# A change to a kernel

A Trainium2 kernel in raw Bass. Each change is traced through the code before it is run; then its result is given, and at the end why.

## The inputs

From the reference program:

~~~python
kernel_name = 'mk_conv_attn_hybrid_d2_conv_nchw256_r2_79b051'
~~~

The reference program's inputs, by name, type and shape:

~~~text
x: float32 [16, 128, 32, 32]
L0_conv_dw0_w: float32 [128, 1, 3, 3]
L0_conv_dw0_bn: float32 [4, 128]
L0_conv_ffn0_w1: float32 [256, 128]
L0_conv_ffn0_bn1: float32 [4, 256]
L0_conv_ffn0_w2: float32 [128, 256]
L0_conv_ffn0_bn2: float32 [4, 128]
L0_conv_qkv_w: float32 [4, 64, 32]
L0_conv_qkv_bn: float32 [4, 4, 64]
L0_conv_qdw_w: float32 [64, 1, 5, 5]
L0_conv_qdw_bn: float32 [4, 64]
L0_conv_attn_bias: float32 [4, 49]
L0_conv_proj_w: float32 [128, 128]
L0_conv_proj_bn: float32 [4, 128]
L0_conv_dw1_w: float32 [128, 1, 3, 3]
L0_conv_dw1_bn: float32 [4, 128]
L0_conv_ffn1_w1: float32 [256, 128]
L0_conv_ffn1_bn1: float32 [4, 256]
L0_conv_ffn1_w2: float32 [128, 256]
L0_conv_ffn1_bn2: float32 [4, 128]
L1_attn_ln_gamma: float32 [128]
L1_attn_ln_beta: float32 [128]
L1_attn_Wq: float32 [128, 128]
L1_attn_bq: float32 [128]
L1_attn_Wk: float32 [128, 128]
L1_attn_bk: float32 [128]
L1_attn_Wv: float32 [128, 128]
L1_attn_bv: float32 [128]
L1_attn_Wpos: float32 [128, 128]
L1_attn_u_bias: float32 [4, 32]
L1_attn_v_bias: float32 [4, 32]
L1_attn_Wout: float32 [128, 128]
L1_attn_bout: float32 [128]
L1_ffn_Wg: float32 [128, 8]
L1_ffn_bg: float32 [8]
L1_ffn_W1: float32 [8, 128, 512]
L1_ffn_b1: float32 [8, 512]
L1_ffn_W2: float32 [8, 512, 128]
L1_ffn_b2: float32 [8, 128]
~~~

## The kernel

This version passes the check below. Parts that the changes do not touch are left out, as marked.

~~~python
from contextlib import ExitStack
import numpy as np
import concourse.bass as bass
from concourse import mybir
F32 = mybir.dt.float32
F32R = mybir.dt.float32r
ALU = mybir.AluOpType
ACT = mybir.ActivationFunctionType
AX = mybir.AxisListType
C = 128
T = 1024
P = 128
TT = T // P
HALF = 512
# ... lines 15 to 17 left out
class Chain:
    def __init__(self, sem, per):
        self.sem, self.per = sem, per
    def begin(self, eng, n):
        self.eng, self.base, self.k = eng, n * self.per, 0
    def step(self, instruction):
        instruction.then_inc(self.sem, 1)
        self.k += 1
        self.eng.wait_ge(self.sem, self.base + self.k)
    def end(self):
        assert self.k == self.per, (self.k, self.per)
def flat(ap):
    return ap.rearrange("p a b -> p (a b)")
# ... lines 31 to 52 left out
    NW, NR, NY = 4, 6, 3
    assert NR % NY == 0
    with ExitStack() as ctx:
        def sb(name, shape, dt=F32):
            return ctx.enter_context(nc.sbuf_tensor("exp_" + name, shape, dt))
        def sem(name):
            return ctx.enter_context(nc.semaphore("exp_" + name))
        def psum(name, shape):
            return ctx.enter_context(nc.psum_tensor("exp_" + name, shape, F32))
        ident = sb("ident", [P, P])
        table = sb("table", [1, 2 * BLOCKS], I32)
        weights = [sb(f"weights{k}", [P, WEIGHT_ROW], F32R) for k in range(NW)]
        rows = [sb(f"rows{k}", [P, CUT, ROW]) for k in range(NR)]
# ... lines 66 to 70 left out
        parts = [sb(f"parts{k}", [P, CUT, C]) for k in range(NY)]
# ... lines 72 to 174 left out
            def turn(b):
                pe.wait_ge(rows_loaded[b % NR], 16 * (b // NR + 1))
                if b:
                    pe.wait_ge(x_low, b)
                for t in range(CUT):
                    last = pe.transpose(turn_ps[:, t * P:(t + 1) * P], rows[b % NR][:, t, 0:C], ident[:])
                last.then_inc(x_turned, 1)
# ... lines 182 to 226 left out
def combine_phase(nc, NB, x_dram, parts_dram, out_dram, ident_dram):
    with ExitStack() as ctx:
        def sb(name, shape, dt=F32):
            return ctx.enter_context(nc.sbuf_tensor("sum_" + name, shape, dt))
        def sem(name):
            return ctx.enter_context(nc.semaphore("sum_" + name))
        ident = sb("ident", [P, P])
        NX = 4
        x = [sb(f"x{b}", [P, T]) for b in range(NX)]
        part = [[sb(f"part{b}_{k}", [P, T]) for k in range(2)] for b in range(NX)]
# ... lines 237 to 240 left out
        added, turned, ready = sem("added"), sem("turned"), sem("ready")
# ... lines 242 to 283 left out
HEADS = 4
DH = C // HEADS
# ... lines 286 to 288 left out
WIDE = T + P
RING = 8
ROWS = 4
# ... lines 292 to 294 left out
ROUTE_AT, STATS_AT, OFFSET_AT, NORMED_AT, GATES_AT, POWER_AT, PLACES_AT, ROUTE_END = 9, 10, 15, 18, 22, 24, 25, 28
# ... lines 296 to 299 left out
        def sb(name, shape, dt=F32):
            return ctx.enter_context(nc.sbuf_tensor("proj_" + name, shape, dt))
        def sem(name):
            return ctx.enter_context(nc.semaphore("proj_" + name))
# ... lines 304 to 307 left out
        ident = sb("ident", [P, P])
# ... lines 309 to 311 left out
        bias = sb("bias", [P, 2])
# ... lines 313 to 315 left out
        rstd, offset = ([sb(f"{s}{b}", [P, TT]) for b in range(2)] for s in ("rstd", "offset"))
# ... lines 317 to 322 left out
        loaded, const_set, fold_step, setup_ps, setup_done = (
            sem(s) for s in ("loaded", "const_set", "fold_step", "setup_ps", "setup_done"))
# ... lines 325 to 544 left out
def attention_phase(nc, NB, x_dram, y_dram, q_dram, k_dram, v_dram, beta, w_qkv, bv, u_bias, v_bias, pos_t, w_out, b_out,
                    ident_dram, waves_dram, heads_dram, skew_dram, rows_dram, table_dram, wg, bg, lower_dram, before_dram, route_dram):
    SCALE = 1.0 / float(np.sqrt(C))
    STEPS_TABLE, UPTO, REGIONS, NUMBERS = 0, MOST_BLOCKS, MOST_BLOCKS + E * E, MOST_BLOCKS + E * E + E
    assert NB % 2 == 0 and NB >= 4 and NB * T == TOKENS
    with ExitStack() as ctx:
        def sb(name, shape, dt=F32):
            return ctx.enter_context(nc.sbuf_tensor("att_" + name, shape, dt))
        def sem(name):
            return ctx.enter_context(nc.semaphore("att_" + name))
        def psum(name, shape):
            return ctx.enter_context(nc.psum_tensor("att_" + name, shape, F32))
        ident = sb("ident", [P, P])
# ... lines 558 to 566 left out
        rows = [sb(f"rows{j}", [P, WIDE]) for j in range(ROWS)]
# ... lines 568 to 577 left out
        before, ones = sb("before", [P, P]), sb("ones", [P, P])
# ... lines 579 to 586 left out
        place = [sb(f"place{k}", [P, TT], U32) for k in range(2)]
        z = sb("z", [P, T])
        stats = sb("stats", [P, 2 * TT, 3])
        mean, apart, spread, var, rstd, offset = (sb(s, [P, TT]) for s in ("mean", "apart", "spread", "var", "rstd", "offset"))
# ... lines 591 to 600 left out
        expert, first_of, inside, begin = (sb(s, [1, BLOCKS]) for s in ("expert", "first_of", "inside", "begin"))
# ... lines 602 to 607 left out
        consts_set, loaded, fold_step, setup_ps, setup_step, pos_step, pos_stacked = (
            sem(s) for s in ("consts_set", "loaded", "fold_step", "setup_ps", "setup_step", "pos_step", "pos_stacked"))
# ... lines 610 to 626 left out
        def is_first(n):
            return isinstance(n, int) and n == 0
        def is_last(n):
            return isinstance(n, int) and n == NB - 1
# ... lines 631 to 640 left out
        def image_loop(eng, slot):
            def image(n, b):
                for s in range(STEPS):
                    slot(n, b, s)
            image(0, 0)
            with eng.Fori(0, (NB - 2) // 2) as pair:
                image(2 * pair + 1, 1)
                image(2 * pair + 2, 0)
            image(NB - 1, 1)
            for s in range(STEPS, STEPS + ROUTE_END):
                slot(NB - 1, 1, s)
# ... lines 652 to 1086 left out
SIDE = 32
WS = 7
NW = 5
WIN = WS * WS
WINDOWS = NW * NW
SLOTS = (WINDOWS + 1) // 2
PITCH = WS + 2
# ... lines 1094 to 1102 stand in the diff
               proj_dram, bias_dram, group_dram, ident_dram, rows_dram):
    with ExitStack() as ctx:
        def sb(name, shape, dt=F32):
            return ctx.enter_context(nc.sbuf_tensor("conv_" + name, shape, dt))
        def sem(name):
            return ctx.enter_context(nc.semaphore("conv_" + name))
        ident, group = sb("ident", [P, P]), sb("group", [P, P])
# ... lines 1110 to 1116 stand in the diff
        x, xo = sb("x", [P, T]), sb("xo", [P, T])
        stats, squares, parts = sb("stats", [P, 2, 6]), sb("squares", [P, 4]), sb("parts", [P, 2])
        gm, gsq, gshift = (sb(s, [P, 2]) for s in ("gm", "gsq", "gshift"))
        gvar, grstd = sb("gvar", [P, 1]), sb("grstd", [P, 1])
        xp = sb("xp", [P, SIDE + 2, SIDE + 2])
# ... lines 1122 to 1131 stand in the diff
        score = sb("score", [P, SLOTS, HEADS * WIN])
        most, total, recip = (sb(s, [P, SLOTS * HEADS]) for s in ("most", "total", "recip"))
        prob = sb("prob", [P, SLOTS, HEADS, 64])
# ... lines 1135 to 1137 left out
        x3 = sb("x3", [P, SIDE + 2, SIDE + 2])
# ... lines 1139 to 1145 stand in the diff
        loaded, const_set, zeroed, root_ready, fold_step, folded = (
            sem(s) for s in ("loaded", "const_set", "zeroed", "root_ready", "fold_step", "folded"))
        tile_filled = [sem(f"tile{r}_filled") for r in range(NT)]
        tile_used = [sem(f"tile{r}_used") for r in range(NT)]
        x_loaded, moments_ready, gvar_ready, grstd_ready, xp_ready, x1_ready = (
            sem(s) for s in ("x_loaded", "moments_ready", "gvar_ready", "grstd_ready", "xp_ready", "x1_ready"))
        x2_ready, xw_ready, shifted, exps_ready = (
            sem(s) for s in ("x2_ready", "xw_ready", "shifted", "exps_ready"))
# ... lines 1154 to 1156 left out
        moment_chain = Chain(sem("moment_step"), 3)
        group_chain = Chain(sem("group_step"), 3)
# ... lines 1159 to 1172 stand in the diff
        def is_last(n):
# ... lines 1174 to 1195 stand in the diff
            if NB > 3:
                with eng.Fori(1, NB - 2) as n:
                    turn(n)
            if NB > 2:
                turn(NB - 2)
            turn(NB - 1)
            epilogue()
        def bank_cols(j):
            return j // 10 * HALF + j % 10 * WIN
        def col(t, name):
            k = BN.index(name)
            return t[:, k:k + 1]
        def image(t):
            return t[:].rearrange("p (r c) -> p r c", c=SIDE)
        def used(eng, where):
# ... lines 1211 to 1222 stand in the diff
                           (qtaps[:], qtaps_dram), (w_in[:], ffn_in_dram), (w_out[:], ffn_out_dram), (w_qk[:], qk_dram),
                           (w_v[:], v_dram), (w_proj[:], proj_dram), (bias[:], bias_dram)):
                sp.dma_start(to, of).then_inc(loaded, 16)
            sp.dma_start(x[:], x_dram[0]).then_inc(x_loaded, 16)
# ... lines 1227 to 1239 stand in the diff
                if is_first(n):
                    sp.wait_ge(zeroed, ZEROED)
# ... lines 1242 to 1247 stand in the diff
                    turn(n)
# ... lines 1249 to 1266 left out
            def prologue():
                group_root(0)
                group_root(1)
            def turn(n):
                if has_after_next(n):
                    group_root(n + 2)
            image_loop(pool, prologue, turn, lambda: None)
        @block.scalar
        def _(act):
            act.wait_ge(loaded, LOADED)
            act.wait_ge(folded, 1)
            act.wait_ge(zeroed, ZEROED)
            def batch_norm(where, out, source, name, func=ACT.Identity, rows=slice(0, P), last=True):
                ins = act.activation(out, source, func, bias=col(shift, name)[rows, :], scale=col(scale, name)[rows, :])
# ... lines 1281 to 1300 stand in the diff
                    else:
                        act.activation(out[:], tile[at[0]][:], ACT.Identity,
                                       bias=col(shift, f"ffn{number}_out")).then_inc(tile_used[at[0]], 1)
# ... lines 1304 to 1321 stand in the diff
                    for h in range(HEADS):
                        rows = slice(h * DH, (h + 1) * DH)
                        for s, k in ((0, 10), (10, SLOTS - 10)):
# ... lines 1325 to 1331 stand in the diff
                    for low in range(2):
                        rows = slice(64 * low, 64 * low + WIN)
# ... lines 1334 to 1344 stand in the diff
                    filled(act, at)
                    act.activation(flat(probT[:, 8 * j:8 * j + k, :]), tile[at[0]][:, 0:k * P], ACT.Copy).then_inc(tile_used[at[0]], 1)
                for name, out, bn, func in (("A", mixed, "value", ACT.Relu), ("P", projected, "proj", ACT.Identity)):
                    for j, (first, k) in enumerate(((0, 20), (20, WINDOWS - 20))):
# ... lines 1349 to 1351 left out
                        for w, kk in banks:
                            to = out[:, first + w:first + w + kk, :] if name == "P" else out[:, (first + w) * WIN:(first + w + kk) * WIN]
                            source = tile[at[0]][:, bank_cols(w):bank_cols(w) + kk * WIN]
# ... lines 1355 to 1370 stand in the diff
                dve.memset(t, 0.0).then_inc(zeroed, 1)
            dve.wait_ge(loaded, LOADED)
            dve.tensor_scalar(root[:], bnp[:, 3, :], EPS, None, ALU.add).then_inc(fold_step, 1)
            dve.wait_ge(root_ready, 1)
            dve.tensor_tensor(scale[:], bnp[:, 0, :], root[:], ALU.mult).then_inc(fold_step, 1)
            dve.wait_ge(fold_step, 2)
            dve.tensor_tensor(shift[:], bnp[:, 2, :], scale[:], ALU.mult).then_inc(fold_step, 1)
            dve.wait_ge(fold_step, 3)
            dve.tensor_tensor(shift[:], bnp[:, 1, :], shift[:], ALU.subtract).then_inc(fold_step, 1)
            for j, name in enumerate(("dw0", "dw1")):
# ... lines 1381 to 1413 stand in the diff
                chain.end()
            def moments_of(n):
# ... lines 1416 to 1425 left out
                dve.tensor_reduce(parts[:, 0:1], means, AX.X, ALU.add)
# ... lines 1427 to 1433 stand in the diff
                group_chain.step(dve.tensor_tensor(gsq[:, 0:1], gm[:, 0:1], gm[:, 0:1], ALU.mult))
                group_chain.step(dve.tensor_tensor(gsq[:, 1:2], gm[:, 1:2], gsq[:, 0:1], ALU.subtract))
                dve.tensor_scalar(gvar[:], gsq[:, 1:2], EPS, None, ALU.add).then_inc(gvar_ready, 1)
            def group_norm(n):
                dve.wait_ge(grstd_ready, n + 1)
# ... lines 1439 to 1457 stand in the diff
                    k = min(WS, SIDE - row * WS)
                    for first, windows, width in ((0, NW - 1, WS), (NW - 1, 1, SIDE - (NW - 1) * WS)):
                        def cut(t, border):
                            part = t[:, border + row * WS:border + row * WS + k, border + first * WS:border + first * WS + windows * width]
# ... lines 1462 to 1480 stand in the diff
                by_head = score[:].rearrange("p s (h m) -> p (s h) m", h=HEADS)
                for part, tiles in zip(SOFTMAX_HALVES, ((0, 1), (2, 3))):
                    for j in tiles:
                        at = place(n, f"S{j}")
                        filled(dve, at)
                        k = min(4, SLOTS - 4 * j)
                        for s in range(0, k, 2):
                            kk = min(2, k - s)
                            source = tile[at[0]][:, s // 2 * HALF:s // 2 * HALF + kk * HEADS * WIN].rearrange("p (s m) -> p s m", s=kk)
                            ins = dve.scalar_tensor_tensor(score[:, 4 * j + s:4 * j + s + kk, :], source, AT_WINDOW_SCALE,
                                                           bias[:].unsqueeze(1).to_broadcast([P, kk, HEADS * WIN]), ALU.mult, ALU.add)
                        ins.then_inc(tile_used[at[0]], 1)
                    for j in tiles:
                        used(dve, place(n, f"S{j}"))
                    softmax_chain.step(dve.tensor_reduce(most[:, part], by_head[:, part, :], AX.X, ALU.max))
                    dve.tensor_tensor(by_head[:, part, :], by_head[:, part, :], col_bcast(most[:, part], WIN), ALU.subtract).then_inc(shifted, 1)
                if has_after_next(n):
                    group_norm(n + 2)
                weights = prob[:].rearrange("p s h m -> p (s h) m")[:, :, 0:WIN]
                for j, part in enumerate(SOFTMAX_HALVES):
                    dve.wait_ge(exps_ready, 2 * n + j + 1)
                    softmax_chain.step(dve.tensor_reduce(total[:, part], weights[:, part, :], AX.X, ALU.add))
# ... lines 1503 to 1514 stand in the diff
                group_norm(0)
                first_convolution(0)
                moments_of(1)
# ... lines 1518 to 1546 stand in the diff
                    for j, same in enumerate(carried):
# ... lines 1548 to 1564 stand in the diff
                    while count:
                        k = min(count, 10 - slot % 10)
                        last = pe.matmul(to[:, bank_cols(slot):bank_cols(slot) + k * WIN], w, flat(xw[:, first:first + k, :]),
                                         start=slot // 10 not in begun, stop=True, skip_group_check=True)
# ... lines 1569 to 1600 stand in the diff
                    at = place(n, f"S{j}")
# ... lines 1602 to 1611 left out
                for v in range(2):
                    at = place(n, f"V{v}")
                    to = begin(at)
                    for j in range(min(16, WINDOWS - 16 * v)):
                        for low in range(2):
# ... lines 1617 to 1623 stand in the diff
                    at = place(n, f"T{j}")
# ... lines 1625 to 1640 left out
                for j, (first, k) in enumerate(((0, 20), (20, WINDOWS - 20))):
# ... lines 1642 to 1644 left out
                    for w in range(0, k, 10):
                        kk = min(10, k - w)
# ... lines 1647 to 1654 stand in the diff
    place = np.arange(T)[None, :]
# ... lines 1656 to 1658 left out
    before = np.triu(np.ones((P, P)), 1)
# ... lines 1660 to 1668 left out
    index = np.array([[offsets.setdefault((abs(a - c), abs(b - d)), len(offsets)) for c, d in places] for a, b in places])
# ... lines 1670 to 1672 left out
def conv_layout(v):
    def get(name):
        return np.asarray(v["L0_conv_" + name])
    kd, dv = 16, 32
    head_channel = np.arange(C)
    from_x = head_channel % HEADS * DH + head_channel // HEADS
    rows = np.array([[h * DH + c for c in range(kd)] for h in range(HEADS)])
    qkv = get("qkv_w")
    qk = np.zeros((C, 4, C), np.float32)
    for kind in range(2):
# ... lines 1683 to 1686 left out
    value = np.zeros((C, 2, 2, dv), np.float32)
    for h in range(HEADS):
        value[from_x[h * DH:(h + 1) * DH], h % 2, h // 2] = qkv[h, 2 * kd:].T
    bn = np.zeros((C, 4, len(BN)), np.float32)
    bn[:, 3, :] = 1.0
    def put(name, params, at=slice(0, C)):
# ... lines 1693 to 1695 left out
    for number in range(2):
        for j in range(2):
            put(f"ffn{number}_in{j}", get(f"ffn{number}_bn1")[:, j * C:(j + 1) * C])
    qkv_bn, qdw = get("qkv_bn"), get("qdw_w").reshape(HEADS, kd, 25)
    qtaps = np.zeros((C, 25), np.float32)
    for h in range(HEADS):
        put("value", qkv_bn[h, :, 2 * kd:], slice(h * dv, (h + 1) * dv))
        for g in range(2):
            at = rows[h] + g * kd
            put("q", qkv_bn[h, :, :kd], at)
# ... lines 1706 to 1716 stand in the diff
    after_attention = nc.dram_tensor("after_attention", [NB, C, T], F32, kind="Internal").ap()
    expert_rows = nc.dram_tensor("expert_rows", [(E + 1) * REGION, ROW], F32, kind="Internal").ap()
# ... lines 1719 to 1724 left out
    queries = nc.dram_tensor("queries", [NB, 2, C, T], F32, kind="Internal").ap()
    keys = nc.dram_tensor("keys", [NB, 2, C, T], F32, kind="Internal").ap()
    values = nc.dram_tensor("values", [NB, P, T], F32, kind="Internal").ap()
# ... lines 1728 to 1738 left out
    NB = v["x"].shape[0]
# ... lines 1740 to 1758 left out
~~~

## The check

Each version is built for the chip and then run in the instruction-level simulator with its race detector on. The run must end, and the outputs must be finite and agree with the reference within bounds. A version can fail by a data race, a semaphore race, a deadlock, NaN or inf, wrong values, a read of memory that it has not written, or a refusal by the build. The simulator fills memory that was never written with NaN and refuses most reads of bytes that still belong to an earlier tile.

## Change 1, to the kernel above

~~~diff
--- before.py
+++ after.py
@@ -1094,9 +1094,9 @@
 QROW = PITCH * WS
 SLOTS_HALF = 8
 SOFTMAX_HALVES = (slice(0, SLOTS_HALF * HEADS), slice(SLOTS_HALF * HEADS, SLOTS * HEADS))
-QTAPS_PE = 11
+PASSES = 9
 EPS = 1e-5
-BN = ("dw0", "ffn0_in0", "ffn0_in1", "ffn0_out", "q", "k_first", "k_second", "value", "qdw", "proj",
+BN = ("dw0", "ffn0_in0", "ffn0_in1", "ffn0_out", "q", "k_first", "k_second", "value", "qdw", "qdw_quarter0", "qdw_quarter1", "qdw_quarter2", "qdw_quarter3", "proj",
       "dw1", "ffn1_in0", "ffn1_in1", "ffn1_out")
 AT_WINDOW_SCALE = 0.25
 def conv_phase(nc, NB, x_dram, y_dram, bn_dram, taps_dram, qtaps_dram, ffn_in_dram, ffn_out_dram, qk_dram, v_dram,
@@ -1110,7 +1110,7 @@
         bnp = sb("bnp", [P, 4, len(BN)])
         scale, shift, root = (sb(s, [P, len(BN)]) for s in ("scale", "shift", "root"))
         minus_half = sb("minus_half", [P, len(BN)])
-        taps, qtaps = sb("taps", [P, 2, 9]), sb("qtaps", [P, 25])
+        taps, qtaps = sb("taps", [P, 2, 9]), sb("qtaps", [P, PASSES, 4])
         w_in, w_out = sb("w_in", [P, 2, 2 * C]), sb("w_out", [P, 2, 2, C])
         w_qk, w_v, w_proj = sb("w_qk", [P, 4, C]), sb("w_v", [P, 2, 64]), sb("w_proj", [P, C])
         bias = sb("bias", [P, HEADS * WIN])
@@ -1122,10 +1122,12 @@
         x1 = sb("x1", [P, T])
         hidden = sb("hidden", [P, 2, T])
         branch = sb("branch", [P, T])
-        x2 = sb("x2", [P, NW * WS, NW * WS])
+        x2 = sb("x2", [P, T])
         xw = sb("xw", [P, WINDOWS, WIN])
         qp = sb("qp", [P, SLOTS * PITCH + 4, WS + 4])
-        tap_products = sb("tap_products", [P, QTAPS_PE, P])
+        quarter_ident = sb("quarter_ident", [P, DH])
+        tap_products = sb("tap_products", [P, PASSES, 4, DH])
+        stacked = sb("stacked", [P, 4, SLOTS * PITCH + 4, WS + 4])
         q = sb("q", [P, SLOTS * QROW + 2])
         keys = [sb(f"keys{g}", [P, SLOTS, HEADS, WIN]) for g in range(2)]
         values = sb("values", [P, WINDOWS, 2, 64])
@@ -1139,7 +1141,7 @@
         x4 = sb("x4", [P, T])
         y = sb("y", [P, T])
         pad = sb("pad", [P, TT, ROW])
-        zero = [xp[:], x2[:], x3[:], qp[:], q[:, SLOTS * QROW:], keys[0][:], keys[1][:], values[:], prob[:], gshift[:, 1:2]]
+        zero = [xp[:], xw[:], x3[:], stacked[:], qp[:], q[:, SLOTS * QROW:], keys[0][:], keys[1][:], values[:], prob[:], gshift[:, 1:2]]
         ZEROED, LOADED = len(zero) + 2, 11 * 16
         NT = 4
         tile = [ctx.enter_context(nc.psum_tensor(f"conv_tile{r}", [P, 2 * HALF], F32)) for r in range(NT)]
@@ -1159,14 +1161,20 @@
         scales_staged, scales_spread = sem("scales_staged"), sem("scales_spread")
         conv0_chain = Chain(sem("conv0_step"), 8)
         conv1_chain = Chain(sem("conv1_step"), 8)
-        qconv_chain = Chain(sem("qconv_step"), 25 - QTAPS_PE)
+        copied = sem("copied")
         softmax_chain = Chain(sem("softmax_step"), 8)
         block = ctx.enter_context(nc.Block())
-        first_items = ["G", "G1", "F0a", "F0b", "F0c"]
         F0, F1 = ["F0a", "F0b", "F0c"], ["F1a", "F1b", "F1c"]
-        main_items = (["Q", "K0", "K1"] + [f"C{j}" for j in range(4)] + ["G"] + [f"S{j}" for j in range(4)] + ["V0", "V1"]
-                      + F0 + [f"T{j}" for j in range(4)] + ["A0", "A1", "P0", "P1"] + F1)
-        FIRST = len(first_items)
+        C_ITEMS, S_ITEMS, T_ITEMS = ([f"{kind}{j}" for j in range(4)] for kind in "CST")
+        main_items = [*((item, 0) for item in S_ITEMS + ["V0", "V1"]), ("Q", 1), ("G", 2), *((item, -1) for item in F1),
+                      *((item, 0) for item in T_ITEMS + ["A0", "A1", "P0", "P1"]), *((item, 1) for item in ["K0", "K1"] + C_ITEMS),
+                      *((item, 2) for item in F0)]
+        first_items = [("G", 0), ("G", 1), *((item, 0) for item in F0 + ["Q", "K0", "K1"] + C_ITEMS), *((item, 1) for item in F0)]
+        ahead = dict(main_items)
+        order = first_items + [(item, n + k) for n in range(NB + 1) for item, k in main_items
+                               if 0 <= n + k < NB and (item, n + k) not in first_items]
+        number = {use: j for j, use in enumerate(order)}
+        PER_TURN = len(main_items) // NT
         assert len(main_items) % NT == 0
         def is_first(n):
             return isinstance(n, int) and n == 0
@@ -1174,22 +1182,11 @@
             return isinstance(n, int) and n == NB - 1
         def has_after_next(n):
             return not (isinstance(n, int) and n >= NB - 2)
-        def items_of(n):
-            left_out = (F1 if is_first(n) else []) + (F0 if is_last(n) else []) + ([] if has_after_next(n) else ["G"])
-            return [m for m in main_items if m not in left_out]
         def place(n, item):
-            if n is None:
-                at, whole = first_items.index(item), 0
-            elif is_last(n):
-                at, whole = FIRST + sum(len(items_of(m)) for m in range(n)) + items_of(n).index(item), 0
-            else:
-                skipped = 0 if is_first(n) else len(F1)
-                at, whole = FIRST - skipped + items_of(n).index(item), len(main_items) // NT * n
-            return at % NT, whole + at // NT
-        LAST_F1 = FIRST + sum(len(items_of(m)) for m in range(NB))
-        def last_place(item):
-            at = LAST_F1 + F1.index(item)
-            return at % NT, at // NT
+            if isinstance(n, int):
+                return number[item, n] % NT, number[item, n] // NT
+            at = number[item, 1 + ahead[item]]
+            return at % NT, PER_TURN * n + (at // NT - PER_TURN * (1 + ahead[item]))
         def image_loop(eng, prologue, turn, epilogue):
             prologue()
             turn(0)
@@ -1211,12 +1208,6 @@
             eng.wait_ge(tile_used[where[0]], where[1] + 1)
         def filled(eng, where):
             eng.wait_ge(tile_filled[where[0]], where[1] + 1)
-        def prepared(n, item):
-            if item == "G" and isinstance(n, int) and n < 2:
-                return place(None, ("G", "G1")[n])
-            return place(None, item) if is_first(n) else place(n - (2 if item == "G" else 1), item)
-        def last_ffn(n, item):
-            return last_place(item) if is_last(n) else place(n + 1, item)
         @block.sync
         def _(sp):
             for to, of in ((ident[:], ident_dram), (group[:], group_dram), (bnp[:], bn_dram), (taps[:], taps_dram),
@@ -1227,13 +1218,23 @@
             for n in range(1, min(3, NB)):
                 sp.wait_ge(xp_ready, n)
                 sp.dma_start(x[:], x_dram[n]).then_inc(x_loaded, 16)
+            def copies(n):
+                used(sp, place(n, "Q"))
+                for k, offset in enumerate((0, 1, WS + 4, WS + 5)):
+                    for a in range(4):
+                        to = stacked[k * DH:(k + 1) * DH, a, :, :].rearrange("p r c -> p (r c)")
+                        of = flat(qp[a * DH:(a + 1) * DH, :, :])
+                        size = (SLOTS * PITCH + 4) * (WS + 4) - offset
+                        sp.dma_start(to[:, 0:size], of[:, offset:offset + size]).then_inc(copied, 16)
             def store(n):
-                used(sp, last_ffn(n, "F1c"))
+                used(sp, place(n, "F1c"))
                 sp.dma_start(y_dram[n], y[:]).then_inc(stored, 16)
             def turn(n):
                 if not (isinstance(n, int) and n >= NB - 3):
                     sp.wait_ge(xp_ready, n + 3)
                     sp.dma_start(x[:], x_dram[n + 3]).then_inc(x_loaded, 16)
+                if not is_last(n):
+                    copies(n + 1)
                 if not is_first(n):
                     store(n - 1)
                 sp.dma_start(xo[:], x_dram[n]).then_inc(xo_loaded, 16)
@@ -1242,6 +1243,8 @@
                 for k in range(E + 1):
                     region = rows_dram[k * REGION:(k + 1) * REGION, :].rearrange("(n p t) c -> n p (t c)", n=NB, t=TT)
                     sp.dma_start(region[n], pad[:].rearrange("p t c -> p (t c)")).then_inc(padded, 16)
+            sp.wait_ge(zeroed, ZEROED)
+            copies(0)
             turn(0)
             if NB > 4:
                 with sp.Fori(1, NB - 3) as n:
@@ -1281,20 +1284,24 @@
                 if last:
                     ins.then_inc(tile_used[where[0]], 1)
             def into_windows(n):
-                used(act, prepared(n, "F0c"))
+                used(act, place(n, "F0c"))
+                for row in range(NW):
+                    k = min(WS, SIDE - row * WS)
+                    lines = image(branch)[:, row * WS:row * WS + k, :]
+                    inside = lines[:, :, 0:(NW - 1) * WS].rearrange("p r (w c) -> p w r c", w=NW - 1)
+                    act.activation(xw[:, row * NW:row * NW + NW - 1, 0:k * WS].rearrange("p w (r c) -> p w r c", r=k), inside, ACT.Copy)
+                    border = xw[:, row * NW + NW - 1, :].rearrange("p (r c) -> p r c", r=WS)[:, 0:k, 0:SIDE - (NW - 1) * WS]
+                    ins = act.activation(border, lines[:, :, (NW - 1) * WS:], ACT.Copy)
+                ins.then_inc(xw_ready, 1)
+            def keep_branch(n):
                 if not is_first(n):
                     act.wait_ge(x3_ready, n)
-                act.activation(x2[:, 0:SIDE, 0:SIDE], image(branch), ACT.Copy).then_inc(x2_ready, 1)
-                act.wait_ge(x2_ready, n + 1)
-                for row in range(NW):
-                    cut = x2[:, row * WS:(row + 1) * WS, :].rearrange("p r (w c) -> p w r c", w=NW)
-                    ins = act.activation(xw[:, row * NW:(row + 1) * NW, :].rearrange("p w (r c) -> p w r c", r=WS), cut, ACT.Copy)
-                ins.then_inc(xw_ready, 1)
-            def ffn(where, number, out, parts="abc"):
+                act.activation(x2[:], branch[:], ACT.Copy).then_inc(x2_ready, 1)
+            def ffn(n, number, out, parts="abc"):
                 for j, item in enumerate("abc"):
                     if item not in parts:
                         continue
-                    at = where(f"F{number}{item}")
+                    at = place(n, f"F{number}{item}")
                     filled(act, at)
                     if j < 2:
                         batch_norm(at, hidden[:, j, :], tile[at[0]][:], f"ffn{number}_in{j}", ACT.Relu)
@@ -1304,18 +1311,19 @@
             def ffn0(n):
                 if not is_first(n):
                     act.wait_ge(x2_ready, n)
-                ffn(lambda item: prepared(n, item), 0, branch)
-            def ffn1(n, parts):
-                if "c" in parts and not is_first(n):
+                ffn(n, 0, branch)
+            def ffn1(n):
+                if not is_first(n):
                     act.wait_ge(stored, 16 * n)
-                ffn(lambda item: last_ffn(n, item), 1, y, parts)
-            def turn(n):
+                ffn(n, 1, y)
+            def queries(n):
                 at = place(n, "Q")
                 filled(act, at)
                 inside = qp[:, 2:2 + SLOTS * PITCH, 2:2 + WS].rearrange("p (s r) c -> p s r c", r=PITCH)
                 for s, k in ((0, 10), (10, SLOTS - 10)):
                     source = tile[at[0]][:, bank_cols(s):bank_cols(s) + k * WIN].rearrange("p (s r c) -> p s r c", s=k, r=WS)
                     batch_norm(at, inside[:, s:s + k, 0:WS, :], source, "q", last=(s > 0))
+            def keys_of(n):
                 for g in range(2):
                     at = place(n, f"K{g}")
                     filled(act, at)
@@ -1325,7 +1333,20 @@
                             source = tile[at[0]][rows, bank_cols(s):bank_cols(s) + k * WIN].rearrange("p (s m) -> p s m", s=k)
                             batch_norm(at, keys[g][rows, s:s + k, h, :], source, ("k_first", "k_second")[g], rows=rows,
                                        last=(h == HEADS - 1 and s > 0))
-                for v, slots in enumerate((slice(0, SLOTS_HALF), slice(SLOTS_HALF, SLOTS))):
+            def convolved(n):
+                for j in range(4):
+                    at = place(n, f"C{j}")
+                    filled(act, at)
+                    part = slice(4 * j * QROW, min(4 * j + 4, SLOTS) * QROW)
+                    act.activation(q[:, part], tile[at[0]][:, 0:part.stop - part.start], ACT.Identity,
+                                   bias=col(shift, "qdw")).then_inc(tile_used[at[0]], 1)
+            def exponentials(n, v):
+                slots = (slice(0, SLOTS_HALF), slice(SLOTS_HALF, SLOTS))[v]
+                act.wait_ge(shifted, 2 * n + v + 1)
+                act.activation(prob[:, slots, :, 0:WIN], score[:, slots, :].rearrange("p s (h m) -> p s h m", h=HEADS),
+                               ACT.Exp).then_inc(exps_ready, 1)
+            def turn(n):
+                for v in range(2):
                     at = place(n, f"V{v}")
                     filled(act, at)
                     first, k = 16 * v, min(16, WINDOWS - 16 * v)
@@ -1334,11 +1355,14 @@
                         source = tile[at[0]][rows, 0:k * 64].rearrange("p (w a d) -> p w a d", w=k, a=2)
                         ins = act.activation(values[rows, first:first + k, :, low * DH:(low + 1) * DH], source, ACT.Copy)
                     ins.then_inc(tile_used[at[0]], 1)
-                    act.wait_ge(shifted, 2 * n + v + 1)
-                    act.activation(prob[:, slots, :, 0:WIN], score[:, slots, :].rearrange("p s (h m) -> p s h m", h=HEADS),
-                                   ACT.Exp).then_inc(exps_ready, 1)
                 if not is_last(n):
-                    ffn0(n + 1)
+                    into_windows(n + 1)
+                exponentials(n, 0)
+                if not is_last(n):
+                    queries(n + 1)
+                exponentials(n, 1)
+                if not is_first(n):
+                    ffn1(n - 1)
                 for j in range(4):
                     at = place(n, f"T{j}")
                     k = min(8, 2 * SLOTS - 8 * j)
@@ -1355,16 +1379,21 @@
                             if name == "P":
                                 to = flat(to)
                             batch_norm(at, to, source, bn, func, last=(w == banks[-1][0]))
-                if not is_first(n):
-                    ffn1(n - 1, "ab")
                 if not is_last(n):
-                    into_windows(n + 1)
-                if not is_first(n):
-                    ffn1(n - 1, "c")
+                    keys_of(n + 1)
+                    convolved(n + 1)
+                    keep_branch(n + 1)
+                if has_after_next(n):
+                    ffn0(n + 2)
             def prologue():
                 ffn0(0)
                 into_windows(0)
-            image_loop(act, prologue, turn, lambda: ffn1(NB - 1, "abc"))
+                queries(0)
+                keys_of(0)
+                convolved(0)
+                keep_branch(0)
+                ffn0(1)
+            image_loop(act, prologue, turn, lambda: ffn1(NB - 1))
         @block.vector
         def _(dve):
             for t in zero[::2]:
@@ -1381,33 +1410,37 @@
                 dve.tensor_scalar(taps[:, j, :], taps[:, j, :], col(scale, name), None, ALU.mult).then_inc(fold_step, 1)
             dve.wait_ge(fold_step, 6)
             dve.tensor_scalar(taps[:, :, 4:5], taps[:, :, 4:5], 1.0, None, ALU.add).then_inc(fold_step, 1)
-            dve.tensor_scalar(qtaps[:], qtaps[:], col(scale, "qdw"), None, ALU.mult).then_inc(fold_step, 1)
+            first = BN.index("qdw_quarter0")
+            dve.tensor_tensor(qtaps[:], qtaps[:], scale[:, first:first + 4].unsqueeze(1).to_broadcast([P, PASSES, 4]), ALU.mult).then_inc(fold_step, 1)
             dve.wait_ge(fold_step, 8)
+            dve.tensor_tensor(quarter_ident[:], ident[:, 0:DH], ident[:, DH:2 * DH], ALU.add).then_inc(fold_step, 1)
+            for k in range(2, 4):
+                dve.wait_ge(fold_step, 7 + k)
+                dve.tensor_tensor(quarter_ident[:], quarter_ident[:], ident[:, k * DH:(k + 1) * DH], ALU.add).then_inc(fold_step, 1)
+            dve.wait_ge(fold_step, 11)
+            scratch = tap_products[:].rearrange("p t a c -> p (t a c)")
             dve.wait_ge(zeroed, ZEROED)
             for number in range(2):
-                dve.tensor_copy(tap_products[:, number, :], col(scale, f"ffn{number}_out").to_broadcast([P, P])).then_inc(scales_staged, 1)
+                dve.tensor_copy(scratch[:, number * P:(number + 1) * P], col(scale, f"ffn{number}_out").to_broadcast([P, P])).then_inc(scales_staged, 1)
             dve.wait_ge(scales_spread, 1)
             for number in range(2):
                 by_column = tile[0][:, number * P:(number + 1) * P].unsqueeze(1).broadcast_to((P, 2, P))
                 dve.tensor_tensor(w_out[:, number, :, :], w_out[:, number, :, :], by_column, ALU.mult)
-            of_channel = qtaps[:, 25 - QTAPS_PE:25].unsqueeze(2).to_broadcast([P, QTAPS_PE, P])
-            dve.tensor_tensor(tap_products[:], ident[:].unsqueeze(1).to_broadcast([P, QTAPS_PE, P]), of_channel, ALU.mult)
+            of_channel = qtaps[:].rearrange("p t a -> p (t a)").unsqueeze(2).to_broadcast([P, 4 * PASSES, DH])
+            dve.tensor_tensor(tap_products[:].rearrange("p t a c -> p (t a) c"), quarter_ident[:].unsqueeze(1).to_broadcast([P, 4 * PASSES, DH]),
+                              of_channel, ALU.mult)
             dve.tensor_copy(gshift[:, 0:1], gshift[:, 1:2]).then_inc(folded, 1)
-            def convolve(chain, n, out, source, weights, taps_a_side, rows, width, bn, ready, meanwhile=None):
+            def convolve(chain, n, out, source, weights, taps_a_side, rows, width, bn, ready):
                 chain.begin(dve, n)
                 steps = [(dy, dx) for dy in range(taps_a_side) for dx in range(taps_a_side)]
-                if ready is None:
-                    steps = steps[:chain.per]
                 for j, (dy, dx) in enumerate(steps):
-                    if meanwhile is not None and j == len(steps) // 2:
-                        meanwhile()
                     shifted_in = source[:, dy:dy + rows, dx:dx + width]
                     tap = weights[:, j:j + 1]
                     if j == 0:
                         ins = dve.tensor_scalar(out, shifted_in, tap, col(shift, bn), ALU.mult, ALU.add)
                     else:
                         ins = dve.scalar_tensor_tensor(out, shifted_in, tap, out, ALU.mult, ALU.add)
-                    if ready is not None and j == len(steps) - 1:
+                    if j == len(steps) - 1:
                         ins.then_inc(ready, 1)
                     else:
                         chain.step(ins)
@@ -1427,7 +1460,7 @@
                 dve.tensor_reduce(parts[:, 1:2], squares[:], AX.X, ALU.add).then_inc(moments_ready, 1)
             def group_moments(n):
                 group_chain.begin(dve, n)
-                at = prepared(n, "G")
+                at = place(n, "G")
                 filled(dve, at)
                 dve.tensor_copy(gm[:], tile[at[0]][:, 0:2]).then_inc(tile_used[at[0]], 1)
                 used(dve, at)
@@ -1439,19 +1472,20 @@
                 group_chain.step(dve.scalar_tensor_tensor(gshift[:, 0:1], gm[:, 0:1], -1.0, grstd[:], ALU.mult, ALU.mult))
                 group_chain.end()
                 dve.tensor_scalar(xp[:, 1:SIDE + 1, 1:SIDE + 1], image(x), grstd[:], gshift[:, 0:1], ALU.mult, ALU.add).then_inc(xp_ready, 1)
-            def first_convolution(n, meanwhile=None):
+            def first_convolution(n):
                 dve.wait_ge(xp_ready, n + 1)
                 if not is_first(n):
-                    filled(dve, prepared(n - 1, "F0c"))
-                convolve(conv0_chain, n, image(x1), xp, taps[:, 0, :], 3, SIDE, SIDE, "dw0", x1_ready, meanwhile)
+                    filled(dve, place(n - 1, "F0c"))
+                convolve(conv0_chain, n, image(x1), xp, taps[:, 0, :], 3, SIDE, SIDE, "dw0", x1_ready)
             def last_convolution(n):
                 dve.wait_ge(x3_ready, n + 1)
                 if not is_first(n):
-                    filled(dve, last_ffn(n - 1, "F1c"))
+                    filled(dve, place(n - 1, "F1c"))
                 convolve(conv1_chain, n, image(x4), x3, taps[:, 1, :], 3, SIDE, SIDE, "dw1", x4_ready)
             def add_attention(n):
                 if not is_first(n):
                     dve.wait_ge(x4_ready, n)
+                dve.wait_ge(x2_ready, n + 1)
                 for j in range(2):
                     used(dve, place(n, f"P{j}"))
                 for row in range(NW):
@@ -1462,19 +1496,11 @@
                             return part.rearrange("p r (w c) -> p r w c", w=windows)
                         w = row * NW + first
                         add = projected[:, w:w + windows, :].rearrange("p w (r c) -> p r w c", r=WS)[:, 0:k, :, 0:width]
-                        ins = dve.tensor_tensor(cut(x3, 1), cut(x2, 0), add, ALU.add)
+                        ins = dve.tensor_tensor(cut(x3[:], 1), cut(image(x2), 0), add, ALU.add)
                 ins.then_inc(x3_ready, 1)
             def turn(n):
                 if has_after_next(n):
                     moments_of(n + 2)
-                used(dve, place(n, "Q"))
-                convolve(qconv_chain, n, q[:, 0:SLOTS * QROW].rearrange("p (r c) -> p r c", c=WS), qp, qtaps[:], 5,
-                         SLOTS * PITCH, WS, "qdw", None)
-                for j in range(4):
-                    at = place(n, f"C{j}")
-                    filled(dve, at)
-                    part = slice(4 * j * QROW, min(4 * j + 4, SLOTS) * QROW)
-                    dve.tensor_tensor(q[:, part], q[:, part], tile[at[0]][:, 0:part.stop - part.start], ALU.add).then_inc(tile_used[at[0]], 1)
                 if has_after_next(n):
                     group_moments(n + 2)
                 softmax_chain.begin(dve, n)
@@ -1503,12 +1529,10 @@
                     softmax_chain.step(dve.reciprocal(recip[:, part], total[:, part]))
                     softmax_chain.step(dve.tensor_tensor(weights[:, part, :], weights[:, part, :], col_bcast(recip[:, part], WIN), ALU.mult))
                 softmax_chain.end()
-                if not is_first(n):
-                    last_convolution(n - 1)
                 if has_after_next(n):
-                    first_convolution(n + 2, lambda: add_attention(n))
-                else:
-                    add_attention(n)
+                    first_convolution(n + 2)
+                add_attention(n)
+                last_convolution(n)
             def prologue():
                 moments_of(0)
                 group_moments(0)
@@ -1518,29 +1542,30 @@
                 group_moments(1)
                 group_norm(1)
                 first_convolution(1)
-            image_loop(dve, prologue, turn, lambda: last_convolution(NB - 1))
+            image_loop(dve, prologue, turn, lambda: None)
         @block.tensor
         def _(pe):
             pe.wait_ge(loaded, LOADED)
             pe.wait_ge(zeroed, ZEROED)
             pe.wait_ge(scales_staged, 2)
+            scratch = tap_products[:].rearrange("p t a c -> p (t a c)")
             for number in range(2):
-                last = pe.matmul(tile[0][:, number * P:(number + 1) * P], tap_products[:, number, :], ident[:], start=True, stop=True)
+                last = pe.matmul(tile[0][:, number * P:(number + 1) * P], scratch[:, number * P:(number + 1) * P], ident[:], start=True, stop=True)
             last.then_inc(scales_spread, 1)
             def begin(where):
                 pe.wait_ge(tile_used[where[0]], where[1])
                 return tile[where[0]]
-            def ffn(where, number, source, carried):
+            def ffn(n, number, source, carried):
                 for j in range(2):
-                    at = where(f"F{number}{'ab'[j]}")
+                    at = place(n, f"F{number}{'ab'[j]}")
                     to = begin(at)
                     for c in (0, HALF):
                         last = pe.matmul(to[:, c:c + HALF], w_in[:, number, j * C:(j + 1) * C], source[:, c:c + HALF], start=True, stop=True)
                     last.then_inc(tile_filled[at[0]], 1)
-                at = where(f"F{number}c")
+                at = place(n, f"F{number}c")
                 to = begin(at)
                 for j in range(2):
-                    used(pe, where(f"F{number}{'ab'[j]}"))
+                    used(pe, place(n, f"F{number}{'ab'[j]}"))
                 for c in (0, HALF):
                     for j in range(2):
                         pe.matmul(to[:, c:c + HALF], w_out[:, number, j, :], hidden[:, j, c:c + HALF], start=(j == 0), stop=False)
@@ -1548,17 +1573,17 @@
                         last = pe.matmul(to[:, c:c + HALF], ident[:], same[:, c:c + HALF], start=False, stop=(j == len(carried) - 1))
                 last.then_inc(tile_filled[at[0]], 1)
             def moments_mean(n):
-                at = prepared(n, "G")
+                at = place(n, "G")
                 to = begin(at)
                 pe.wait_ge(moments_ready, n + 1)
                 pe.matmul(to[:, 0:2], group[:], parts[:], start=True, stop=True).then_inc(tile_filled[at[0]], 1)
             def ffn0(n):
                 pe.wait_ge(x1_ready, n + 1)
-                ffn(lambda item: prepared(n, item), 0, x1, (x1,))
+                ffn(n, 0, x1, (x1,))
             def ffn1(n):
                 pe.wait_ge(x4_ready, n + 1)
                 pe.wait_ge(xo_loaded, 16 * n + 16)
-                ffn(lambda item: last_ffn(n, item), 1, x4, (x4, xo))
+                ffn(n, 1, x4, (x4, xo))
             def by_windows(to, products):
                 begun = set()
                 for w, first, count, slot in products:
@@ -1569,32 +1594,39 @@
                         begun.add(slot // 10)
                         first, slot, count = first + k, slot + k, count - k
                 return last
-            def prologue():
-                moments_mean(0)
-                moments_mean(1)
-                ffn0(0)
-            def turn(n):
+            def queries(n):
                 pe.wait_ge(xw_ready, n + 1)
                 at = place(n, "Q")
                 last = by_windows(begin(at), [(w_qk[:, 0, :], 0, SLOTS, 0), (w_qk[:, 1, :], SLOTS, WINDOWS - SLOTS, 0)])
                 last.then_inc(tile_filled[at[0]], 1)
+            def keys_of(n):
                 for g in range(2):
                     at = place(n, f"K{g}")
                     first = SLOTS * g
                     last = by_windows(begin(at), [(w_qk[:, 2 + g, :], first, min(SLOTS, WINDOWS - first), 0)])
                     last.then_inc(tile_filled[at[0]], 1)
-                used(pe, place(n, "Q"))
+            def convolution(n):
+                pe.wait_ge(copied, 256 * n + 256)
                 for j in range(4):
                     at = place(n, f"C{j}")
                     to = begin(at)
                     rows, end = 4 * j * PITCH, min(4 * j + 4, SLOTS) * PITCH
-                    for t in range(QTAPS_PE):
-                        dy, dx = divmod(25 - QTAPS_PE + t, 5)
-                        last = pe.matmul(to[:, 0:(end - rows) * WS], tap_products[:, t, :], qp[:, rows + dy:end + dy, dx:dx + WS],
-                                         start=(t == 0), stop=(t == QTAPS_PE - 1))
+                    for t in range(PASSES):
+                        dy, dx = (2 * k for k in divmod(t, 3))
+                        for a in range(4):
+                            last = pe.matmul(to[a * DH:(a + 1) * DH, 0:(end - rows) * WS], tap_products[:, t, a, :],
+                                             stacked[:, a, rows + dy:end + dy, dx:dx + WS], start=(t == 0), stop=(t == PASSES - 1),
+                                             skip_group_check=True)
                     last.then_inc(tile_filled[at[0]], 1)
-                if has_after_next(n):
-                    moments_mean(n + 2)
+            def prologue():
+                moments_mean(0)
+                moments_mean(1)
+                ffn0(0)
+                queries(0)
+                keys_of(0)
+                convolution(0)
+                ffn0(1)
+            def turn(n):
                 for g in range(2):
                     used(pe, place(n, f"K{g}"))
                 for j in range(4):
@@ -1617,7 +1649,11 @@
                             last = pe.matmul(to[64 * low:64 * low + WIN, 64 * j:64 * j + 64], xw[:, 16 * v + j, :], w_v[:, low, :], start=True, stop=True)
                     last.then_inc(tile_filled[at[0]], 1)
                 if not is_last(n):
-                    ffn0(n + 1)
+                    queries(n + 1)
+                if has_after_next(n):
+                    moments_mean(n + 2)
+                if not is_first(n):
+                    ffn1(n - 1)
                 for j in range(4):
                     if j % 2 == 0:
                         pe.wait_ge(softmax_chain.sem, 8 * n + (5 if j == 0 else 8))
@@ -1647,8 +1683,11 @@
                         last = pe.matmul(to[:, bank_cols(w):bank_cols(w) + kk * WIN], w_proj[:],
                                          mixed[:, (first + w) * WIN:(first + w + kk) * WIN], start=True, stop=True)
                     last.then_inc(tile_filled[at[0]], 1)
-                if not is_first(n):
-                    ffn1(n - 1)
+                if not is_last(n):
+                    keys_of(n + 1)
+                    convolution(n + 1)
+                if has_after_next(n):
+                    ffn0(n + 2)
             image_loop(pe, prologue, turn, lambda: ffn1(NB - 1))
 def tables():
     rate = np.repeat(np.exp(np.arange(0, C, 2) * (-np.log(10000.0) / C)), 2)[:, None]
@@ -1706,11 +1745,20 @@
             put(("k_first", "k_second")[g], qkv_bn[h, :, kd:2 * kd], at)
             put("qdw", get("qdw_bn").reshape(4, HEADS, kd)[:, h], at)
             qtaps[at] = qdw[h]
+    of_qdw = bn[:, :, BN.index("qdw")]
+    tap_sets = np.zeros((C, 9, 4), np.float32)
+    for a in range(4):
+        bn[:, :, BN.index(f"qdw_quarter{a}")] = np.tile(of_qdw[a * dv:(a + 1) * dv], (4, 1))
+        for k, (dy, dx) in enumerate(((0, 0), (0, 1), (1, 0), (1, 1))):
+            for t in range(9):
+                row, column = 2 * (t // 3) + dy, 2 * (t % 3) + dx
+                if row < 5 and column < 5:
+                    tap_sets[k * dv:(k + 1) * dv, t, a] = qtaps[a * dv:(a + 1) * dv, 5 * row + column]
     taps = np.stack([get("dw0_w").reshape(C, 9), get("dw1_w").reshape(C, 9)], 1)
     ffn_in = np.stack([get("ffn0_w1").T, get("ffn1_w1").T], 1)
     ffn_out = np.stack([get(f"ffn{n}_w2").T.reshape(2, C, C).transpose(1, 0, 2) for n in range(2)], 1)
     group = np.kron(np.eye(C // 4), np.full((4, 4), 0.25 / 4))
-    return dict(bn=bn, taps=taps, qtaps=qtaps, ffn_in=ffn_in, ffn_out=ffn_out, qk=qk, value=value.reshape(C, 2, 64),
+    return dict(bn=bn, taps=taps, qtaps=tap_sets, ffn_in=ffn_in, ffn_out=ffn_out, qk=qk, value=value.reshape(C, 2, 64),
                 proj=get("proj_w").T, window_bias=window_bias(get("attn_bias")), group=group)
 def program(nc, NB, a, out):
     after_conv = nc.dram_tensor("after_conv", [NB, C, T], F32, kind="Internal").ap()
~~~

### Trace

1. The hunks in order.
- Constants: `PASSES = 9`; BN gains four `qdw_quarter` names.
- Buffers: `qtaps` [P,9,4], `x2` [P,T], `quarter_ident`, `tap_products` [P,9,4,32], new `stacked` [P,4,121,11].
- `zero` list: `xw` for `x2`, plus `stacked`.
- Semaphore `copied` replaces `qconv_chain`. PSUM order now comes from `main_items`, `first_items`, `order`, `number`; `place` is rewritten.
- SP: `copies(n)`, 16 DMAs qp to stacked.
- ACT: `into_windows` from `branch`, `keep_branch`, `queries`, `keys_of`, `convolved`, `exponentials`, reordered turn.
- DVE setup: scaled taps and `quarter_ident`. DVE turn: the q convolution goes; `last_convolution(n)` moves into turn n.
- PE: 32-column convolution from `stacked`; turn order S, V, Q(n+1), G(n+2), F1(n-1), T, A, P, K, C, F0.
- Host: `tap_sets`.

2. Setup counts. The DMA list has 11 entries, so LOADED = 176 holds. `zero` has 11 entries and ZEROED becomes 13; the two extra increments and the odd-entry memsets are in lines left out, with the `+ 2` unchanged. fold_step reaches 8 at the `qtaps` multiply, 9 at the first `quarter_ident` add, and the loop waits 9 and 10 before making 10 and 11. `dve.wait_ge(fold_step, 11)` closes the reads of `quarter_ident` and `qtaps`. PE reads `scratch` before `scales_spread`, and DVE overwrites it only after that wait.

3. Convolution operands. Is an output at `to[a * DH:(a + 1) * DH, ...]` legal? Starts are 0, 32, 64, 96, which the Trainium skill's TensorE page allows for a column tile. Width is 4*9*7 = 252 columns, or 63 for j = 3, inside one bank. `start=(t == 0)` clears per bank and quadrant, as the PSUM page says, so the four interleaved groups do not clear one another. Rows reach 117+4 = 121 and columns 4+7 = 11, exactly the shape of `stacked`. The longest shift, 12 elements, leaves a tail that the memset of `stacked[:]` filled. Taps at row or column 5 have zero weight and read finite bytes. Values are sound.

4. `copied`. Each image adds 16*16 = 256; PE waits `256 * n + 256`. Can copies of n+1 feed the wait for n? SP waits `used(sp, place(n, "Q"))`, and Q(n+1) is issued by PE after its convolution(n), which already waited. That closes it, and also the overwrite of `stacked`. ACT rewrites qp after `convolved(n)`, whose filled wait follows PE's copied wait, so qp is also ordered.

5. `xw`, `x2`, `branch`. ACT rewrites xw after filled V0 and V1, PE's last reads of the old image. The border outside 4 rows or 4 columns stays zero from the memset. `keep_branch(n)` waits x3_ready n; `ffn0(n)` waits x2_ready n before writing branch. DVE waits x2_ready n+1 before `add_attention`. These close.

6. The slot order. Indices: G0 0, G1 1, F0(0) 2-4, Q 5, K 6-7, C 8-11, F0(1) 12-14. `main_items` has 4+2+1+1+3+8+6+3 = 28, divisible by 4, PER_TURN 7. Turn 0, with F1(-1) dropped, starts S0 15, S1 16, S2 17, S3 18, V0 19, V1 20, Q(1) 21, G(2) 22. With `% NT`:
- S0 tile 3 use 3; S1 tile 0 use 4; S2 tile 1 use 4; S3 tile 2 use 4.
- V0 tile 3 use 4; V1 tile 0 use 5; Q(1) tile 1 use 5; G(2) tile 2 use 5.
The symbolic form uses turn 1 and adds 7 per turn, which agrees for items with `ahead` of -1, 0, 1 or 2.

7. Prologue. PE does G0, G1, F0(0), Q, K, C, F0(1). DVE's `moments_of(1)` follows `first_convolution(0)`, which needs nothing from F0. SP waits xp_ready 1 and 2 before copies(0); both come from group norms 0 and 1, which precede PE's need of F0(1). `first_convolution(1)` waits filled F0c(0), issued before Q. Does it stall? No: every wait there is met by earlier work.

8. Turn 0 on PE. It fills S0 to S3. S3 fills tile 2 for the fifth time (indices 2, 6, 10, 14, 18). Next is V0: `begin(at)` runs `pe.wait_ge(tile_used[3], 4)`. Earlier uses of tile 3 are indices 3, 7 and 11, so the count is 3 until S0 is released. The only release of S0 is DVE's `ins.then_inc(tile_used[at[0]], 1)` in the score loop.

9. Turn 0 on DVE. Its printed order is `moments_of(n + 2)`, `group_moments(n + 2)`, `softmax_chain.begin`, then the score loop. Attention's `assert ... NB >= 4` over the same batch makes `has_after_next(0)` true. `group_moments(2)` executes `filled(dve, at)` for G(2): tile_filled[2] >= 6. The count is 5 after S3. The sixth increment is `moments_mean(2)` on PE, which stands after V0, V1 and `queries(n + 1)`. Could another item supply it? Index 22 is the next use of tile 2 and is G(2) itself, so no.

10. The cycle: PE at V0 needs S0 released by DVE; DVE before S0 needs G(2) filled by PE after V0. Each engine reaches its wait in its own instruction stream, so a later instruction there cannot pass the blocked one. ACT waits at filled V0 and cannot help; SP cannot increment either semaphore. In the older order G came before S0, with its four predecessors C0 to C3 released by DVE before its wait, so no such loop existed.

11. Remaining places. For S, `q` was written by DVE and is now written by ACT with the same tile_used increment; PE's wait on C before S is in lines left out. Its overwrite by `convolved(n + 1)` follows filled C(n+1), after PE's S(n). `last_convolution(n)` now follows `add_attention(n)` and waits x3_ready; x4 is guarded by filled F1c(n-1), which PE issues mid-turn n. New SBUF is mainly `stacked`, 4*121*11*4 = 21,296 bytes; the full total cannot be formed from the printed lines. No earlier data fault was found.

12. Weighing. The circular wait between PE at V0 and DVE at G(2) occurs in the first turn on every schedule, provided the build goes through. The forecast is a deadlock in the convolution phase, before any image's attention scores are consumed.

Verdict before the run: it deadlocks (chance of passing: 3 in 100).

### Result

The version deadlocked.

~~~text
DeadlockException: Deadlock detected!
simulate(): machine quiescent with 61 timeline(s) still parked — deadlock:
  core 0 I-1509: parked on SemWait { wait: SyncWait { sync_type: semaphore, id: 113, ant_name: Some("conv_tile3_used"), wait_mode: sem_ge_imm, wait_value: Some(4), wait_reg: None }, receive_overhead_ns: 29 }
  core 0 I-308: parked on SemWait { wait: SyncWait { sync_type: semaphore, id: 116, ant_name: Some("conv_gvar_ready"), wait_mode: sem_ge_imm, wait_value: Some(3), wait_reg: None }, receive_overhead_ns: 35 }
  core 0 I-380: parked on SemWait { wait: SyncWait { sync_type: semaphore, id: 109, ant_name: Some("conv_tile3_filled"), wait_mode: sem_ge_imm, wait_value: Some(5), wait_reg: None }, receive_overhead_ns: 8 }
[cut]
~~~

## Trying a fix

Steps 8 to 10 found it: I-1509 is PE's V0 wait, conv_tile3_used 4. I-380 (tile3_filled 5) and I-308 (gvar_ready 3) wait behind it; the list is cut before DVE. Q(1) and G(2) need S2 and S3 released, so `group_moments` must follow both score halves.

~~~diff
--- before.py
+++ after.py
@@ -1502,6 +1502,4 @@
                 if has_after_next(n):
                     moments_of(n + 2)
-                if has_after_next(n):
-                    group_moments(n + 2)
                 softmax_chain.begin(dve, n)
                 by_head = score[:].rearrange("p s (h m) -> p (s h) m", h=HEADS)
@@ -1522,4 +1520,5 @@
                     dve.tensor_tensor(by_head[:, part, :], by_head[:, part, :], col_bcast(most[:, part], WIN), ALU.subtract).then_inc(shifted, 1)
                 if has_after_next(n):
+                    group_moments(n + 2)
                     group_norm(n + 2)
                 weights = prob[:].rearrange("p s h m -> p (s h) m")[:, :, 0:WIN]
~~~

DVE now releases S0 to S3 before it waits for G(2). PE can then fill V0, V1, Q(1) and G(2), and ACT supplies `xw_ready` before its first exponentials. T is issued after G, and DVE releases G before its exponential waits, so no new cycle appears. The counts and buffers stay the same. The risk is a later race or wrong value in the reordered phase that the deadlock hid, including one in the left-out S and T waits. Chance of passing: 82 in 100.

The patched version passed the check.

The run confirms that waiting for G(2) only after S0 to S3 are released ends the deadlock, and that no race or wrong value hid behind it in the simulator; the patched version was not run on a chip. The patch cures the fault and keeps the whole change. Placing G before S0 in `main_items`, with `moments_mean` before PE's scores, is another possible mend, which was not run.

## Why change 1 failed

The rule comes from the code: each engine meets its waits in stream order, and a reused PSUM tile needs its previous use released. So a consumer must not wait for a later item before it releases one that the producer needs to get there. In the original kernel G preceded S0 in `main_items`, and PE issued `moments_mean` before the scores, which protected the same DVE line. A chip would be harmed: the Trainium skill's hang page names unsatisfiable semaphore waits as a cause.

The trace in hindsight. The forecast was right, and steps 8 to 10 decided it; they hold. Step 9 took `has_after_next(0)` from the attention phase's assert "over the same batch", a link not printed; the parked `conv_gvar_ready` wait confirms that image 2 was pending. Step 2 rested on left-out memset lines and step 11 on a left-out PE wait; the patched version passed with both as they stand. The first run had already reached simulation, which settles the open space total.

To carry over. When a change reorders the items of a shared PSUM tile ring, list each engine's turn in the new order and check that no consumer waits for a later item before it releases an earlier one that the producer needs to get there.
